# A change to a kernel

A Trainium2 kernel in raw Bass. Each change is traced through the code before it is run; then its result is given, and at the end why.

## The inputs

From the reference program:

~~~python
kernel_name = 'mk_adaln_attn_ffn_d1_seqx_r8_685fd6'
~~~

The reference program's inputs, by name, type and shape:

~~~text
x: float32 [128, 32, 256]
cond_2048: float32 [128, 256]
L0_cond_W_ih: float32 [256, 768]
L0_cond_W_hh: float32 [256, 768]
L0_cond_b_ih: float32 [768]
L0_cond_b_hh: float32 [768]
L0_attn_Wq: float32 [256, 256]
L0_attn_bq: float32 [256]
L0_attn_Wk: float32 [256, 256]
L0_attn_bk: float32 [256]
L0_attn_Wv: float32 [256, 256]
L0_attn_bv: float32 [256]
L0_attn_Wo: float32 [256, 256]
L0_attn_bo: float32 [256]
L0_cond2_coupling: float32 [256, 256]
L0_cond2_bias: float32 [256]
L0_ffn_w_gate: float32 [832, 256]
L0_ffn_w_up: float32 [832, 256]
L0_ffn_w_down: float32 [256, 832]
~~~

## The kernel

This version passes the check below. Parts that the changes do not touch are left out, as marked.

~~~python
import math
from contextlib import ExitStack
import concourse.bass as bass
from concourse import mybir
F32 = mybir.dt.float32
BF16 = mybir.dt.bfloat16
FP16 = mybir.dt.float16
F32R = mybir.dt.float32r
ALU = mybir.AluOpType
ACT = mybir.ActivationFunctionType
X = mybir.AxisListType.X
T = 32
B = 128
NI = 832
NK = 7
DT = 0.01
EPSILON = 0.08
ALPHA = 0.7
BETA = 0.8
CLAMP = 20.0
HALF = 1536.0
MAGIC = 12582912.0 + 0x6600
TINY = 1e-5
def bulk_units():
    first = [("gi", 0, m) for m in range(6)]
    at_step = []
    for t in range(T):
        n, i = divmod(t, 2)
        here = [("gi", n + 1, 3 * i + m) for m in range(3)] if n < 15 else []
        here += [("qk", n - 1, 2 * i + m) for m in range(2)] if n > 0 else []
        at_step.append(here)
    last = [("qk", 15, i) for i in range(4)]
    number = {u: i for i, u in enumerate(first + sum(at_step, []) + last)}
    return first, at_step, last, number
def build(nc, xT, condT, wih, whh, bih, bhh, wq, wk, wv, wo, bqkvo, coupT, cbias, wgT, wuT, wdT, out):
    c = DT / 2
    K1 = EPSILON * c
    A = K1 * BETA
    SH = ALPHA / BETA
    n2 = 1 - A + A * A
    n3 = 1 - 2 * A * n2
    U = 3 / K1
# ... lines 43 to 50 left out
    with ExitStack() as ctx:
        def sb(name, shape, dt=F32):
            return ctx.enter_context(nc.sbuf_tensor(name, shape, dt))
        def sem(name):
            return ctx.enter_context(nc.semaphore(name))
        PS = ctx.enter_context(nc.psum_tensor("PS", [128, 8, 512], F32))
        x_s = sb("x_s", [128, 2, T * B])
# ... lines 58 to 60 left out
        cond = sb("cond", [128, 2, B])
# ... lines 62 to 67 left out
        ba = sb("ba", [128, 4, 2])
        cb = sb("cb", [128, 2])
# ... lines 70 to 72 left out
        wsum = sb("wsum", [128, 4])
        wmean = sb("wmean", [128, 4])
        wscale = sb("wscale", [128, 4])
        big = sb("big", [128, 8256])
        kp = lambda d: d.rearrange("(k p) n -> p k n", p=128)
        halves = lambda a: a.rearrange("p (k n) -> p k n", k=2)
        two = lambda a: a.rearrange("p (m n) -> p m n", m=2)
        raw = lambda a: a.bitcast(F32R)
        flat = lambda a: a.rearrange("p k n -> p (k n)")
# ... lines 82 to 91 left out
        w_src = [stages[0][:, 0:2 * NI], stages[1][:, 0:2 * NI], stages[2]]
        w_dst = [flat(wg_q), flat(wu_q), flat(wd_q)]
# ... lines 94 to 102 left out
        PR, PN, PZ = PS[:, 0, 0:256], PS[:, 1, 0:256], PS[:, 2, 0:256]
        cut = lambda at, n: halves(part[:, at:at + n])
        v_hi, v_lo = ([cut(at, 1024), cut(at + 2048, 1024)] for at in (0, 1024))
        wv_hi, wv_lo, wo_hi, wo_lo = cut(5120, 512), cut(5632, 512), cut(8192, 512), cut(8704, 512)
        f_hi, f_lo = ([a] * 7 + [b] for a, b in ((cut(6144, 1024), v_hi[0]), (cut(7168, 1024), v_lo[0])))
        Vs = [big[:, 1024 * r:1024 * (r + 1)].rearrange("p (g n) -> p g n", g=4) for r in range(2)]
        PT = [big[:, 2048 + 2048 * r:4096 + 2048 * r].rearrange("p (u n) -> p u n", u=16) for r in range(2)]
        Sc, Sm, Ee, Pn = (big[:, 6144 + 512 * i:6656 + 512 * i].rearrange("p (u n) -> p u n", u=16)
                          for i in range(4))
        mx, sm, ri = (big[:, 8192 + 16 * i:8208 + 16 * i] for i in range(3))
        banks = PS[:, 0:4, :].rearrange("p g n -> p (g n)").rearrange("p (u n) -> p u n", u=16)
        feats = PS[:, 5:7, :].rearrange("p g n -> p (g n)").rearrange("p (g k n) -> p g k n", g=4, k=2)
        bc = lambda v: v.rearrange("p (u o) -> p u o", o=1).broadcast_to([128, 16, 32])
        quads = [slice(32 * j, 32 * j + 32) for j in range(4)]
        unit = lambda g, hd: (hd % 2) * 8 + g * 2 + hd // 2
        out_bank = lambda i, m: {(6, 1): 0, (7, 0): 1, (7, 1): 3}.get((i, m), 7)
        pos = [0]
        h_all = flat(h_s[:, :, :])
        areas = [h_all[:, 2240:4096], h_all[:, 5888:8192], flat(q_s[:, :, :]), big[:, :]]
        def take(n):
            if pos[0] + n > areas[0].shape[1]:
                areas.pop(0)
                pos[0] = 0
            at = pos[0]
            pos[0] += n
            return areas[0][:, at:at + n]
        coupU = halves(take(512))
        id_q1, id_s2, id_z3 = (take(128) for _ in range(3))
        qn = [take(256) for _ in range(2)]
        pn = [take(256) for _ in range(2)]
# ... lines 133 to 140 left out
        hf = take(NK * 128)
        sm_ = take(64)
        wvec = take(8)
        mag = take(2)
        qiT = halves(take(128).bitcast(BF16))
        hqT = take(NK * 64).bitcast(BF16).rearrange("p (k n) -> p k n", k=NK)
        bfh = lambda bank, a, n: PS[:, bank, a:a + n // 2].bitcast(FP16)
# ... lines 148 to 151 left out
        drive = k_s[:, 0, 1792:3840].rearrange("p (r k n) -> p r k n", r=2, k=2)
        I_at = lambda t: drive[:, t // 4 % 2, :, t % 4 * B:(t % 4 + 1) * B]
        x1n = [k_s[:, 1, 1792 + 256 * r:2048 + 256 * r] for r in range(2)]
        by416 = lambda a: a.rearrange("p (s n) -> p s n", s=2)
        q_at = lambda i, a, n=1: sm_[:, 8 * (i % 4) + a:8 * (i % 4) + a + n]
        h_at = lambda i, a, n=1: sm_[:, 32 + 8 * (i % 4) + a:32 + 8 * (i % 4) + a + n]
        wide = lambda a, n: a.broadcast_to([128, n])
# ... lines 159 to 162 left out
        ld_b, ld_whh, ld_cond, ld_ba, ld_wqk, ld_wv, ld_cb = (
            sem(n) for n in ("ld_b", "ld_whh", "ld_cond", "ld_ba", "ld_wqk", "ld_wv", "ld_cb"))
# ... lines 165 to 174 left out
        s_wv, s_vs0, s_wo, s_zero, s_vhi, s_split = (
            sem(n) for n in ("s_wv", "s_vs0", "s_wo", "s_zero", "s_vhi", "s_split"))
        s_S, s_Vp, s_pv, s_o = sem("s_S"), sem("s_Vp"), sem("s_pv"), sem("s_o")
        s_V, s_sc, s_e, s_fhi = sem("s_V"), sem("s_sc"), sem("s_e"), sem("s_fhi")
        s_mx, s_sm, s_sum, s_ri, s_P, s_PT, s_F, s_add = (
            sem(n) for n in ("s_mx", "s_sm", "s_sum", "s_ri", "s_P", "s_PT", "s_F", "s_add"))
        s_wz, s_abs, s_wsum, s_wmean, s_wrec, s_wup, s_wlow, s_wq, s_wd = (
            sem(n) for n in ("s_wz", "s_abs", "s_wsum", "s_wmean", "s_wrec", "s_wup", "s_wlow", "s_wq", "s_wd"))
        s_q0, s_cb, s_mag, s_cp = sem("s_q0"), sem("s_cb"), sem("s_mag"), sem("s_cp")
        s_x1t, s_x1k, s_dr = sem("s_x1t"), sem("s_x1k"), sem("s_dr")
        s_th, s_sq, s_w, s_ps, s_next, s_seed = (sem(n) for n in ("s_th", "s_sq", "s_w", "s_ps", "s_next", "s_seed"))
# ... lines 186 to 190 left out
        s_red, s_tq, s_s1, s_hN, s_mxh, s_thh, s_s2, s_osc, s_out, s_wvec = (
            sem(n) for n in ("s_red", "s_tq", "s_s1", "s_hN", "s_mxh", "s_thh", "s_s2", "s_osc", "s_out", "s_wvec"))
# ... lines 193 to 196 left out
        def slot_free(e, u):
            if number[u] >= 5:
                kind, a, b = numbered[number[u] - 5]
                if kind == "gi":
                    e.wait_ge(s_gi, 6 * a + b + 1)
                else:
                    e.wait_ge(s_qk, 4 * a + b + 1)
# ... lines 204 to 242 left out
        def tensor(pe):
# ... lines 244 to 297 left out
            def scores(i):
                if i:
                    pe.wait_ge(s_sc, i)
                else:
                    pe.wait_ge(s_qk, 64)
                for g in range(4):
                    for hd in range(4):
                        a, kk, at, u = 64 * (hd % 2), hd // 2, (4 * i + g) * 128, unit(g, hd)
                        r = pe.matmul(PS[:, u // 4, u % 4 * 128:(u % 4 + 1) * 128], q_s[a:a + 64, kk, at:at + 128],
                                      k_s[a:a + 64, kk, at:at + 128], start=True, stop=True)
                r.then_inc(s_S, 1)
            def values(i, hf):
# ... lines 310 to 315 left out
                if (i, hf) != (0, 0):
                    pe.wait_ge(s_V, 2 * i + hf)
                for g in (2 * hf, 2 * hf + 1):
                    passes = [(x[:, k, g * 128:(g + 1) * 128], w[:, k, :]) for k in range(2)
# ... lines 320 to 323 left out
                r.then_inc(s_Vp, 1)
            def feats_of(i):
                pe.wait_ge(s_V, 2 * i + 2)
                if i:
                    pe.wait_ge(s_F, i)
                pe.wait_ge(s_PT, i + 1)
                for g in range(4):
                    for hd in range(4):
                        a, off = 64 * (hd % 2), ((g % 2) * 2 + hd // 2) * 128
                        r = pe.matmul(PS[a:a + 64, 5 + g // 2, off:off + 128], Vs[i % 2][:, g, hd * 64:(hd + 1) * 64],
                                      PT[i % 2][:, unit(g, hd), :], start=True, stop=True)
                r.then_inc(s_pv, 1)
            def weight_sum(w):
                pe.wait_ge(s_abs, w + 1)
                pe.matmul(PS[:, 7, w:w + 1], ones[:, :], wsum[:, w:w + 1], start=True, stop=True).then_inc(s_wsum, 1)
            def project(i, m):
                bank, ms = out_bank(i, m), slice(m * 128, (m + 1) * 128)
                if (i, m) == (0, 0):
                    pe.wait_ge(s_wo, 2)
                elif m == 0 and i in (3, 4, 5):
                    pe.wait_ge(s_wmean, i - 2)
                elif bank == 7:
                    pe.wait_ge(s_add, 2 * i + m)
                else:
                    pe.wait_ge(s_sc, 8)
                pe.wait_ge(s_F, i + 1)
                passes = [(w[:, k, ms], x[:, k, :]) for k in range(2)
                          for w, x in ((wo_lo, f_hi[i]), (wo_hi, f_lo[i]), (wo_hi, f_hi[i]))]
                for n, (w, x) in enumerate(passes):
                    r = pe.matmul(PS[:, bank, :], raw(w), raw(x), start=n == 0, stop=n == 5)
                r.then_inc(s_o, 1)
            for i in range(10):
                if i < 8:
# ... lines 357 to 360 left out
                if i >= 2:
                    if i in (5, 6, 7):
                        pe.wait_ge(s_add, 2 * (i - 2))
                        weight_sum(i - 5)
                    project(i - 2, 0)
# ... lines 366 to 371 left out
            def add(m, w, x):
                return pe.matmul(PS[:, m, 0:128], w, x, start=False, stop=True, skip_group_check=True)
            def coupled(slot, scale=None, x=None):
                pe.wait_ge(s_seed, 2 * slot + 1)
                pe.wait_ge(s_th, 2 * slot + 1)
                add(0, coupU[:, 0, 0:128], cm(th, 0))
                pe.wait_ge(s_seed, 2 * slot + 2)
                add(1, coupU[:, 0, 128:256], cm(th, 0))
                pe.wait_ge(s_th, 2 * slot + 2)
                for m in range(2):
                    r = add(m, coupU[:, 1, m * 128:(m + 1) * 128], cm(th, 1))
                    if x is not None:
                        r = add(m, scale, cm(x, m))
                    r.then_inc(s_ps, 1)
            pe.wait_ge(s_cp, 4)
            for t in range(T + 4):
# ... lines 388 to 413 left out
                if 0 <= t - 3 < T:
                    i = t - 3
                    if i:
                        pe.wait_ge(s_osc, i)
                        pe.wait_ge(s_x1k, i)
                    else:
                        pe.wait_ge(s_wd, 2)
                    pe.wait_ge(s_hqT, i + 1)
                    for k in range(NK):
                        r = pe.matmul(po, hqT[0:pk[k], k, :], wd_q[0:pk[k], k, :], start=k == 0, stop=k == NK - 1)
# ... lines 424 to 461 left out
        def scalar(ac):
            def gi_out(u):
                kind, n, m = u
                if n == 0 and m == 0:
                    ac.wait_ge(s_bg, 2)
                ac.wait_ge(s_bulk, number[u] + 1)
                ac.activation(gi[:, n % 2, m, :], bulk_bank(u), ACT.Identity, bias=bg[:, m:m + 1]).then_inc(s_gi, 1)
# ... lines 469 to 486 left out
            def keep_values(i, hf):
                if i >= 2 and hf == 0:
                    ac.wait_ge(s_pv, i - 1)
                ac.wait_ge(s_Vp, 2 * i + hf + 1)
                ac.activation(Vs[i % 2][:, 2 * hf:2 * hf + 2, :].rearrange("p g n -> p (g n)"), PS[:, 4, :],
                              ACT.Copy).then_inc(s_V, 1)
            def keep_scores(i):
                if i:
                    ac.wait_ge(s_sm, i)
                else:
                    ac.wait_ge(s_hb, T)
                ac.wait_ge(s_S, i + 1)
                for r in quads:
                    o = ac.activation(Sc[r], banks[r, :, r], ACT.Copy, scale=0.5)
                o.then_inc(s_sc, 1)
            def keep_feats(i):
                four = lambda a, kk: a[:, kk, :].rearrange("p (g n) -> p g n", g=4)
                if 0 < i < 7:
                    ac.wait_ge(s_o, 2 * i)
                ac.wait_ge(s_pv, i + 1)
                for kk in range(2):
                    o = ac.activation(raw(four(f_hi[i], kk)), feats[:, :, kk, :], ACT.Identity,
                                      bias=ba[:, 2, kk:kk + 1])
                o.then_inc(s_fhi, 1)
            def weight_abs(w):
                ac.wait_ge(ld_wd if w == 2 else ld_w[w], 32 if w == 2 else 16)
                if w == 1:
                    ac.wait_ge(s_Vp, 8)
                if w == 2:
                    ac.wait_ge(s_wz, 1)
                    ac.wait_ge(s_Vp, 10)
                ac.activation(w_dst[w], w_src[w], ACT.Abs, accum_out=wsum[:, w:w + 1]).then_inc(s_abs, 1)
            for i in range(9):
                if i == 8:
                    keep_feats(7)
                if i < 8:
                    keep_scores(i)
                    keep_values(i, 0)
                    if i:
                        ac.wait_ge(s_P, i)
                    ac.wait_ge(s_sm, i + 1)
                    ac.activation(Ee, Sm, ACT.Exp).then_inc(s_e, 1)
                    if 4 <= i < 7:
                        weight_abs(i - 4)
                    keep_values(i, 1)
                if 1 <= i < 8:
                    keep_feats(i - 1)
            def drive_block(n, k):
                ac.activation(drive[:, n % 2, k, :], x_s[:, k, n * 512:(n + 1) * 512], ACT.Identity,
                              bias=cb[:, k:k + 1], scale=U).then_inc(s_dr, 1)
            def stage(slot):
                s = slot % 4
                src = qn[slot // 4 % 2] if s == 0 else qs[s - 1]
                for m in range(2):
                    if slot == 0:
                        ac.wait_ge(s_q0, 1)
                    elif s == 0:
                        ac.wait_ge(s_q, slot // 2 - 1 + m)
                    else:
                        ac.wait_ge(s_next, 2 * slot - 1 + m)
                    ac.activation(cm(th, m), cm(src, m), ACT.Tanh).then_inc(s_th, 1)
                ac.activation(sqP, src, ACT.Square, scale=math.sqrt(cube[s])).then_inc(s_sq, 1)
            ac.wait_ge(s_cb, 1)
            ac.wait_ge(s_add, 16)
            for k in range(2):
                drive_block(0, k)
            for t in range(T + 4):
                rk = t < T
                if rk:
                    stage(4 * t)
                if 0 <= t - 3 < T:
                    i = t - 3
                    ac.wait_ge(s_s2, i + 1)
                    ac.activation(hf[:, 0:NI], hN[i % 2], ACT.Identity, scale=h_at(i, 4), bias=mag[:, 0:1]).then_inc(s_hf, 1)
                if rk:
                    stage(4 * t + 1)
                if 0 <= t - 1 < T:
                    i = t - 1
                    if i == 0:
                        ac.wait_ge(s_mag, 2)
                    ac.wait_ge(s_s1, i + 1)
                    ac.activation(qf, pq, ACT.Identity, scale=q_at(i, 4), bias=mag[:, 0:1]).then_inc(s_qf, 1)
                if 0 <= t - 3 < T:
                    ac.wait_ge(s_turnh, t - 2)
# ... lines 571 to 591 left out
                if 0 <= t - 1 < T:
                    i = t - 1
                    ac.wait_ge(s_tq, i + 1)
                    ac.wait_ge(s_gate, i + 1)
                    ac.activation(by416(sg), pg, ACT.Silu, scale=q_at(i, 2)).then_inc(s_sg, 1)
                if 0 <= t - 3 < T:
                    i = t - 3
                    if i >= 2:
                        ac.wait_ge(s_st[i % 2], 16 * (i // 2))
                    ac.wait_ge(s_down, i + 1)
                    ac.wait_ge(s_x1t, min(i + 2, T))
                    ac.activation(ob[i % 2], po, ACT.Copy, scale=h_at(i, 2)).then_inc(s_osc, 1)
        def vector(ve):
            ve.wait_ge(ld_b, 32)
            ve.tensor_tensor(bg[:, 0:4], bi[:, 0:4], bh[:, 0:4], ALU.add).then_inc(s_bg, 1)
            ve.tensor_copy(bg[:, 4:6], bi[:, 4:6]).then_inc(s_bg, 1)
            for i in range(3):
                ve.wait_ge(ld_wih[i], 16)
            ve.tensor_copy(raw(wih_hi), wih_s).then_inc(s_wih, 1)
            ve.wait_ge(ld_x0[1], 32)
            ve.tensor_copy(raw(x_hi[1]), x_s[:, :, 256:512]).then_inc(s_x1, 1)
            ve.wait_ge(s_x1, 1)
            ve.tensor_tensor(raw(x_lo[1]), x_s[:, :, 256:512], x_hi[1], ALU.subtract).then_inc(s_x1, 1)
            ve.wait_ge(s_wih, 1)
            ve.tensor_tensor(raw(wih_lo), wih_s, wih_hi, ALU.subtract).then_inc(s_wih, 1)
            ve.wait_ge(ld_wqk, 32)
            ve.tensor_copy(raw(wqk_hi), wqk_s).then_inc(s_wqk, 1)
            ve.wait_ge(s_wqk, 1)
            ve.tensor_tensor(raw(wqk_lo), wqk_s, wqk_hi, ALU.subtract).then_inc(s_wqk, 1)
            def qk_out(u):
                kind, j, i = u
                w, m = divmod(i, 2)
                dst = (q_s, k_s)[w][:, m, :].rearrange("p (b t) -> p t b", t=T)[:, 2 * j:2 * j + 2, :]
                if j == 0 and i == 0:
                    ve.wait_ge(ld_ba, 16)
                ve.wait_ge(s_bulk, number[u] + 1)
                ve.tensor_scalar(dst, bulk_bank(u).rearrange("p (t b) -> p t b", t=2), ba[:, w, m:m + 1], None,
                                 ALU.add).then_inc(s_qk, 1)
# ... lines 630 to 686 left out
            def maximum(i):
                ve.wait_ge(s_sc, i + 1)
                ve.tensor_reduce(mx, Sc, X, ALU.max).then_inc(s_mx, 1)
                if i:
                    ve.wait_ge(s_e, i)
                ve.wait_ge(s_mx, i + 1)
                ve.tensor_tensor(Sm, Sc, bc(mx), ALU.subtract).then_inc(s_sm, 1)
            def normal(i):
                ve.wait_ge(s_e, i + 1)
                ve.tensor_reduce(sm, Ee, X, ALU.add).then_inc(s_sum, 1)
                ve.wait_ge(s_sum, i + 1)
                ve.reciprocal(ri, sm).then_inc(s_ri, 1)
                ve.wait_ge(s_ri, i + 1)
                ve.tensor_tensor(Pn, Ee, bc(ri), ALU.mult).then_inc(s_P, 1)
            def turn(i):
                if i < 2:
                    ve.wait_ge(s_zero, i + 1)
                else:
                    ve.wait_ge(s_pv, i - 1)
                ve.wait_ge(s_P, i + 1)
                for r in quads:
                    o = ve.transpose(PT[i % 2][r, :, r], Pn[r, :, :])
                o.then_inc(s_PT, 1)
            def keep_feats(i):
                four = lambda a, kk: a[:, kk, :].rearrange("p (g n) -> p g n", g=4)
                ve.wait_ge(s_fhi, i + 1)
                for kk in range(2):
                    o = ve.scalar_tensor_tensor(raw(four(f_lo[i], kk)), feats[:, :, kk, :], ba[:, 2, kk:kk + 1],
                                                four(f_hi[i], kk), ALU.add, ALU.subtract)
                o.then_inc(s_F, 1)
            def residual(i, m):
                xd = x_s[:, m, :].rearrange("p (t b) -> p t b", b=B)[:, :, 16 * i:16 * i + 16]
                ve.wait_ge(s_o, 2 * i + m + 1)
                ve.scalar_tensor_tensor(xd, PS[:, out_bank(i, m), :].rearrange("p (b t) -> p t b", t=T),
                                        ba[:, 3, m:m + 1], xd, ALU.add, ALU.add).then_inc(s_add, 1)
            def weight_mean(w):
                ve.wait_ge(s_wsum, w + 1)
                ve.tensor_scalar(wmean[:, w:w + 1], PS[:, 7, w:w + 1], 1.0 / (NI * 256), TINY, ALU.mult,
                                 ALU.max).then_inc(s_wmean, 1)
            def weight_scale(w):
                ve.wait_ge(s_wmean, w + 1)
                ve.reciprocal(wscale[:, w:w + 1], wmean[:, w:w + 1]).then_inc(s_wrec, 1)
                ve.wait_ge(s_wrec, w + 1)
                ve.tensor_scalar(w_dst[w], w_src[w], wscale[:, w:w + 1], 0.5, ALU.mult, ALU.is_gt).then_inc(s_wup, 1)
            def weight_lower(w):
                ve.wait_ge(s_wup, w + 1)
                ve.tensor_scalar(w_src[w], w_src[w], wscale[:, w:w + 1], -0.5, ALU.mult, ALU.is_lt).then_inc(s_wlow, 1)
            def weight_half(at):
                ve.wait_ge(s_wlow, 3)
                ve.tensor_tensor(w_dst[2][:, at:at + 896], w_dst[2][:, at:at + 896], w_src[2][:, at:at + 896],
                                 ALU.subtract).then_inc(s_wd, 1)
            for i in range(10):
                if i == 9:
                    condf = flat(cond[:, :, :])
                    ve.wait_ge(s_split, 7)
                    ve.wait_ge(s_S, 8)
                    ve.tensor_copy(qn[0], condf)
                    ve.tensor_scalar(pn[0], condf, SH, U, ALU.subtract, ALU.mult).then_inc(s_q0, 1)
                    ve.wait_ge(ld_cb, 16)
                    ve.tensor_scalar(cb[:, :], cb[:, :], SH, U, ALU.subtract, ALU.mult).then_inc(s_cb, 1)
                if i == 8:
                    keep_feats(7)
                if i in (5, 6, 7):
                    weight_mean(i - 5)
                if i < 8:
                    maximum(i)
                if i >= 2:
                    residual(i - 2, 0)
                if i < 8:
                    normal(i)
                if i >= 2:
                    residual(i - 2, 1)
                if i < 8:
                    turn(i)
                if 1 <= i < 8:
                    keep_feats(i - 1)
                if i == 5:
                    weight_scale(0)
                if i == 6:
                    weight_lower(0)
                if i == 7:
                    weight_scale(1)
                if i == 8:
                    weight_lower(1)
                if i == 3:
                    ve.wait_ge(s_Vp, 8)
                    ve.memset(stages[2][64:128, 1536:1792], 0.0).then_inc(s_wz, 1)
            ve.wait_ge(s_pv, 8)
            ve.memset(mag, MAGIC).then_inc(s_mag, 1)
            ve.memset(hf[:, NI:NK * 128], MAGIC).then_inc(s_mag, 1)
            ve.wait_ge(s_wmean, 3)
            ve.memset(wvec, 1.0 / 127.0).then_inc(s_wvec, 1)
            ve.wait_ge(s_wvec, 1)
            ve.tensor_scalar(wvec[:, 1:3], wmean[:, 0:2], 1.0 / 127.0, None, ALU.mult).then_inc(s_wvec, 1)
            ve.tensor_scalar(wvec[:, 4:5], wmean[:, 2:3], 1.0 / 127.0, None, ALU.mult).then_inc(s_wvec, 1)
            def seed_1(t):
                if t:
                    ve.wait_ge(s_p, t)
                else:
                    ve.wait_ge(s_add, 16)
                ve.wait_ge(s_dr, 2 * (t // 4) + 2)
                for m in range(2):
                    if t:
                        ve.wait_ge(s_next, 8 * t - 1 + m)
                    ve.tensor_tensor(PS[:, m, 0:128], I_at(t)[:, m], cm(pn[t % 2], m), ALU.subtract).then_inc(s_seed, 1)
            def seed_2(t):
                for m in range(2):
                    ve.wait_ge(s_next, 8 * t + 1 + m)
                    ve.scalar_tensor_tensor(PS[:, m, 0:128], cm(pn[t % 2], m), -(1 - A), I_at(t)[:, m], ALU.mult,
                                            ALU.add).then_inc(s_seed, 1)
            def seed_3(t):
                ve.wait_ge(s_W3, t + 1)
                for m in range(2):
                    ve.wait_ge(s_next, 8 * t + 3 + m)
                    ve.scalar_tensor_tensor(PS[:, m, 0:128], cm(qn[t % 2], m), (1 + 2 * A * kap) / (2 * c4), cm(W3, m),
                                            ALU.mult, ALU.add).then_inc(s_seed, 1)
            def seed_4(t):
                ve.wait_ge(s_dq, t + 1)
                ve.wait_ge(s_WZ, t + 1)
                for m in range(2):
                    ve.wait_ge(s_next, 8 * t + 5 + m)
                    ve.scalar_tensor_tensor(PS[:, m, 0:128], cm(dq, m), 1 / c4, cm(WZ, m), ALU.mult,
                                            ALU.add).then_inc(s_seed, 1)
            def cubic(slot, src):
                s = slot % 4
                ve.wait_ge(s_sq, slot + 1)
                ve.scalar_tensor_tensor(w_, sqP, cube[s] * own[s], src, ALU.subtract, ALU.mult).then_inc(s_w, 1)
            def nexts(slot, dst):
                ve.wait_ge(s_w, slot + 1)
                for m in range(2):
                    ve.wait_ge(s_ps, 2 * slot + m + 1)
                    ve.scalar_tensor_tensor(dst(m), PS[:, m, 0:128], of_ps[slot % 4], cm(w_, m), ALU.mult,
                                            ALU.subtract).then_inc(s_next, 1)
            for t in range(T + 4):
                q = qn[t % 2]
                rk = t < T
                def product(i, g):
                    at = slice(g * 416, (g + 1) * 416)
                    ve.scalar_tensor_tensor(hN[i % 2][:, at], pg[:, g], q_at(i, 3), sg[:, at], ALU.mult,
                                            ALU.mult).then_inc(s_hN, 1)
                if rk:
                    seed_1(t)
# ... lines 829 to 834 left out
                if 0 <= t - 1 < T:
                    i = t - 1
                    ve.wait_ge(s_turnq, i + 1)
                    ve.tensor_reduce(q_at(i, 0), pq, X, ALU.max, apply_absolute_value=True).then_inc(s_red, 1)
                if rk:
                    cubic(4 * t, q)
                if 0 <= t - 1 < T:
                    ve.wait_ge(s_red, t)
                    if t == 1:
                        ve.wait_ge(s_wvec, 3)
                    ve.scalar_tensor_tensor(q_at(i, 1, 3), wide(q_at(i, 0), 3), TINY, wvec[:, 0:3], ALU.max,
                                            ALU.mult).then_inc(s_tq, 1)
                if rk:
                    nexts(4 * t, lambda m: cm(qs[0], m))
# ... lines 849 to 851 left out
                    ve.wait_ge(s_tq, t)
                    ve.reciprocal(q_at(t - 1, 4), q_at(t - 1, 1)).then_inc(s_s1, 1)
                if t == 0:
                    weight_scale(2)
                if t < T - 1:
                    ve.wait_ge(s_t1, t + 1)
                    ve.wait_ge(s_next, 8 * t + 2)
                    ve.scalar_tensor_tensor(t2, t1, horner[1], qs[0], ALU.mult, ALU.add).then_inc(s_t2, 1)
                if 0 <= t - 2 < T:
                    product(t - 2, 1)
# ... lines 862 to 864 left out
                if rk:
                    seed_3(t)
                if t == 0:
                    weight_lower(2)
                if 0 <= t - 2 < T:
                    i = t - 2
                    ve.wait_ge(s_hN, 2 * i + 2)
                    ve.tensor_reduce(h_at(i, 0), hN[i % 2], X, ALU.max, apply_absolute_value=True).then_inc(s_mxh, 1)
                if rk:
                    cubic(4 * t + 2, qs[1])
                if 0 <= t - 2 < T:
                    ve.wait_ge(s_mxh, i + 1)
                    ve.scalar_tensor_tensor(h_at(i, 1, 2), wide(h_at(i, 0), 2), TINY, wvec[:, 3:5], ALU.max,
                                            ALU.mult).then_inc(s_thh, 1)
                if rk:
                    nexts(4 * t + 2, lambda m: cm(qs[2], m))
                if rk:
                    seed_4(t)
                if t == 0:
                    weight_half(0)
                if t < T - 1:
                    ve.wait_ge(s_t2, t + 1)
                    ve.wait_ge(s_next, 8 * t + 4)
                    ve.scalar_tensor_tensor(t3, t2, horner[2], qs[1], ALU.mult, ALU.add).then_inc(s_t3, 1)
                if 0 <= t - 2 < T:
                    ve.wait_ge(s_thh, i + 1)
                    ve.reciprocal(h_at(i, 4), h_at(i, 1)).then_inc(s_s2, 1)
                if t < T - 1:
                    ve.wait_ge(s_t3, t + 1)
                    ve.wait_ge(s_next, 8 * t + 6)
                    ve.scalar_tensor_tensor(t4, t3, horner[3], qs[2], ALU.mult, ALU.add).then_inc(s_t4, 1)
                if rk:
                    cubic(4 * t + 3, qs[2])
                    nexts(4 * t + 3, lambda m: PS[:, m, 128:256])
                    for m in range(2):
                        ve.wait_ge(s_next, 8 * t + 7 + m)
                        ve.tensor_scalar(cm(qn[(t + 1) % 2], m), PS[:, m, 128:256], CLAMP, -CLAMP, ALU.min,
                                         ALU.max).then_inc(s_q, 1)
                if t == 0:
                    weight_half(896)
        def gpsimd(po_):
            po_.memset(ones[:, :], 1.0).then_inc(s_const, 1)
            po_.memset(ident[:, :], 0.0).then_inc(s_const, 1)
# ... lines 908 to 930 left out
            for i in range(9):
                if i < 7:
                    src, hi, lo = h_s[:, :, (i + 1) * 512:(i + 2) * 512], v_hi[(i + 1) % 2], v_lo[(i + 1) % 2]
                    if i:
                        po_.wait_ge(s_Vp, 2 * i)
                    po_.tensor_copy(raw(hi), src).then_inc(s_vhi, 1)
                    po_.wait_ge(s_vhi, i + 1)
                    po_.tensor_tensor(raw(lo), src, hi, ALU.subtract).then_inc(s_split, 1)
                if i == 6:
                    po_.wait_ge(s_wlow, 1)
                    po_.tensor_tensor(w_dst[0], w_dst[0], w_src[0], ALU.subtract).then_inc(s_wq, 1)
                if i == 8:
                    po_.wait_ge(ld_coup, 16)
                    po_.wait_ge(s_Vp, 16)
                    po_.tensor_scalar(coupU, coup, U, 0.0, ALU.mult, ALU.add).then_inc(s_cp, 1)
                    for dst, f in ((id_q1, (1 - kap) / c4), (id_s2, -kap / c4), (id_z3, (2 - 2 * kap) / c4)):
                        po_.tensor_scalar(dst, ident[:, :], f, 0.0, ALU.mult, ALU.add).then_inc(s_cp, 1)
                    po_.wait_ge(s_wlow, 2)
                    po_.tensor_tensor(w_dst[1], w_dst[1], w_src[1], ALU.subtract).then_inc(s_wq, 1)
            for t in range(T + 4):
                p, q = pn[t % 2], qn[t % 2]
                if t < T:
                    if t:
                        po_.wait_ge(s_p, t)
                    else:
                        po_.wait_ge(s_q0, 1)
                    if t < T - 1:
                        po_.tensor_scalar(v1, p, horner[0], 0.0, ALU.mult, ALU.add).then_inc(s_v1, 1)
                    po_.tensor_scalar(u3, p, -n2, 0.0, ALU.mult, ALU.add).then_inc(s_u3, 1)
                    po_.wait_ge(s_seed, 8 * t + 2)
                    if t < T - 1:
                        if t:
                            po_.wait_ge(s_q, 2 * t)
                        po_.wait_ge(s_v1, t + 1)
                        po_.tensor_tensor(t1, v1, q, ALU.add).then_inc(s_t1, 1)
                    po_.tensor_scalar(uz, p, -n3, 0.0, ALU.mult, ALU.add).then_inc(s_uz, 1)
                    if t < T - 1:
                        po_.wait_ge(s_t2, t + 1)
                    else:
                        po_.wait_ge(s_seed, 8 * t + 4)
                    po_.wait_ge(s_dr, 2 * (t // 4) + 2)
                    po_.wait_ge(s_u3, t + 1)
                    po_.tensor_tensor(two(W3), two(u3), I_at(t), ALU.add).then_inc(s_W3, 1)
                    po_.tensor_tensor(dq, qs[0], q, ALU.subtract).then_inc(s_dq, 1)
                    po_.wait_ge(s_seed, 8 * t + 6)
                    po_.wait_ge(s_uz, t + 1)
                    po_.tensor_tensor(two(WZ), two(uz), I_at(t), ALU.add).then_inc(s_WZ, 1)
                if 0 <= t - 4 < T:
                    i = t - 4
                    po_.wait_ge(s_x1k, i + 1)
                    po_.wait_ge(s_osc, i + 1)
                    po_.tensor_tensor(ob[i % 2], ob[i % 2], x1n[i % 2], ALU.add).then_inc(s_out, 1)
                if t < T - 1:
                    po_.wait_ge(s_t4, t + 1)
# ... lines 985 to 992 left out
def kernel(x, cond_2048, L0_cond_W_ih, L0_cond_W_hh, L0_cond_b_ih, L0_cond_b_hh, L0_attn_Wq, L0_attn_bq,
# ... lines 994 to 999 left out
    def cols(b):
        return np.asarray(b).reshape(-1, 128).T
# ... lines 1002 to 1014 left out
    args = [nc.dram_tensor(k, v.shape, mb.dt.from_np(v.dtype), kind="ExternalInput").ap() for k, v in arrays.items()]
    out = nc.dram_tensor("out", (128, 32, 256), mb.dt.float32, kind="ExternalOutput").ap()
# ... lines 1017 to 1020 left out
~~~

## The check

Each version is built for the chip and then run in the instruction-level simulator with its race detector on. The run must end, and the outputs must be finite and agree with the reference within bounds. A version can fail by a data race, a semaphore race, a deadlock, NaN or inf, wrong values, a read of memory that it has not written, or a refusal by the build. The simulator fills memory that was never written with NaN and refuses most reads of bytes that still belong to an earlier tile. The race detector takes semaphore waits and drains, with what follows from them, as order. Queue order serves between TensorE's matmuls and transposes, except in the row-tile case below; on another engine it does not order a compute instruction's write after an earlier compute instruction's read, whatever the distance. It also counts as data races, when nothing orders them, two engines on one PSUM bank and 32-partition quadrant, reads included; two matmuls from different row tiles of one tiling mode into one bank and quadrant; and two Pool instructions in which different Q7 cores both read or both write the same 16 partitions, the cores being counted from each operand's start partition. A wait on an engine's compute instruction covers its earlier compute instructions. Most reads of SBUF or PSUM bytes last written under another tensor's name are refused, padding included.

## Change 1, to the kernel above

~~~diff
--- before.py
+++ after.py
@@ -73,6 +73,7 @@
         wsum = sb("wsum", [128, 4])
         wmean = sb("wmean", [128, 4])
         wscale = sb("wscale", [128, 4])
+        mag = sb("mag", [128, 2])
         big = sb("big", [128, 8256])
         kp = lambda d: d.rearrange("(k p) n -> p k n", p=128)
         halves = lambda a: a.rearrange("p (k n) -> p k n", k=2)
@@ -111,11 +112,11 @@
                           for i in range(4))
         mx, sm, ri = (big[:, 8192 + 16 * i:8208 + 16 * i] for i in range(3))
         banks = PS[:, 0:4, :].rearrange("p g n -> p (g n)").rearrange("p (u n) -> p u n", u=16)
-        feats = PS[:, 5:7, :].rearrange("p g n -> p (g n)").rearrange("p (g k n) -> p g k n", g=4, k=2)
+        feats = [PS[:, 5:7, :]] * 7 + [PS[:, 3:5, :]]
         bc = lambda v: v.rearrange("p (u o) -> p u o", o=1).broadcast_to([128, 16, 32])
         quads = [slice(32 * j, 32 * j + 32) for j in range(4)]
         unit = lambda g, hd: (hd % 2) * 8 + g * 2 + hd // 2
-        out_bank = lambda i, m: {(6, 1): 0, (7, 0): 1, (7, 1): 3}.get((i, m), 7)
+        out_bank = lambda i, m: {(5, 1): 2, (6, 1): 0, (7, 0): 1, (7, 1): 2}.get((i, m), 7)
         pos = [0]
         h_all = flat(h_s[:, :, :])
         areas = [h_all[:, 2240:4096], h_all[:, 5888:8192], flat(q_s[:, :, :]), big[:, :]]
@@ -141,7 +142,6 @@
         hf = take(NK * 128)
         sm_ = take(64)
         wvec = take(8)
-        mag = take(2)
         qiT = halves(take(128).bitcast(BF16))
         hqT = take(NK * 64).bitcast(BF16).rearrange("p (k n) -> p k n", k=NK)
         bfh = lambda bank, a, n: PS[:, bank, a:a + n // 2].bitcast(FP16)
@@ -152,6 +152,7 @@
         drive = k_s[:, 0, 1792:3840].rearrange("p (r k n) -> p r k n", r=2, k=2)
         I_at = lambda t: drive[:, t // 4 % 2, :, t % 4 * B:(t % 4 + 1) * B]
         x1n = [k_s[:, 1, 1792 + 256 * r:2048 + 256 * r] for r in range(2)]
+        drive_done = lambda t: 2 * (t // 4) + 4 if t else 2
         by416 = lambda a: a.rearrange("p (s n) -> p s n", s=2)
         q_at = lambda i, a, n=1: sm_[:, 8 * (i % 4) + a:8 * (i % 4) + a + n]
         h_at = lambda i, a, n=1: sm_[:, 32 + 8 * (i % 4) + a:32 + 8 * (i % 4) + a + n]
@@ -178,8 +179,8 @@
         s_V, s_sc, s_e, s_fhi = sem("s_V"), sem("s_sc"), sem("s_e"), sem("s_fhi")
         s_mx, s_sm, s_sum, s_ri, s_P, s_PT, s_F, s_add = (
             sem(n) for n in ("s_mx", "s_sm", "s_sum", "s_ri", "s_P", "s_PT", "s_F", "s_add"))
-        s_wz, s_abs, s_wsum, s_wmean, s_wrec, s_wup, s_wlow, s_wq, s_wd = (
-            sem(n) for n in ("s_wz", "s_abs", "s_wsum", "s_wmean", "s_wrec", "s_wup", "s_wlow", "s_wq", "s_wd"))
+        s_wz, s_abs, s_wsum, s_wmean, s_wrec, s_wrnd, s_wtop, s_wq, s_wd = (
+            sem(n) for n in ("s_wz", "s_abs", "s_wsum", "s_wmean", "s_wrec", "s_wrnd", "s_wtop", "s_wq", "s_wd"))
         s_q0, s_cb, s_mag, s_cp = sem("s_q0"), sem("s_cb"), sem("s_mag"), sem("s_cp")
         s_x1t, s_x1k, s_dr = sem("s_x1t"), sem("s_x1k"), sem("s_dr")
         s_th, s_sq, s_w, s_ps, s_next, s_seed = (sem(n) for n in ("s_th", "s_sq", "s_w", "s_ps", "s_next", "s_seed"))
@@ -324,13 +325,15 @@
                 r.then_inc(s_Vp, 1)
             def feats_of(i):
                 pe.wait_ge(s_V, 2 * i + 2)
-                if i:
-                    pe.wait_ge(s_F, i)
+                if i == 7:
+                    pe.wait_ge(s_sc, 8)
+                elif i:
+                    pe.wait_ge(s_F, 2 * i)
                 pe.wait_ge(s_PT, i + 1)
                 for g in range(4):
                     for hd in range(4):
-                        a, off = 64 * (hd % 2), ((g % 2) * 2 + hd // 2) * 128
-                        r = pe.matmul(PS[a:a + 64, 5 + g // 2, off:off + 128], Vs[i % 2][:, g, hd * 64:(hd + 1) * 64],
+                        a = 64 * (hd % 2)
+                        r = pe.matmul(feats[i][a:a + 64, hd // 2, g * 128:(g + 1) * 128], Vs[i % 2][:, g, hd * 64:(hd + 1) * 64],
                                       PT[i % 2][:, unit(g, hd), :], start=True, stop=True)
                 r.then_inc(s_pv, 1)
             def weight_sum(w):
@@ -342,15 +345,19 @@
                     pe.wait_ge(s_wo, 2)
                 elif m == 0 and i in (3, 4, 5):
                     pe.wait_ge(s_wmean, i - 2)
+                elif (i, m) == (6, 0):
+                    pe.wait_ge(s_add, 11)
+                elif (i, m) == (7, 1):
+                    pe.wait_ge(s_add, 12)
                 elif bank == 7:
                     pe.wait_ge(s_add, 2 * i + m)
                 else:
                     pe.wait_ge(s_sc, 8)
-                pe.wait_ge(s_F, i + 1)
-                passes = [(w[:, k, ms], x[:, k, :]) for k in range(2)
-                          for w, x in ((wo_lo, f_hi[i]), (wo_hi, f_lo[i]), (wo_hi, f_hi[i]))]
-                for n, (w, x) in enumerate(passes):
-                    r = pe.matmul(PS[:, bank, :], raw(w), raw(x), start=n == 0, stop=n == 5)
+                for k in range(2):
+                    pe.wait_ge(s_F, 2 * i + k + 1)
+                    passes = [(w[:, k, ms], x[:, k, :]) for w, x in ((wo_lo, f_hi[i]), (wo_hi, f_lo[i]), (wo_hi, f_hi[i]))]
+                    for n, (w, x) in enumerate(passes):
+                        r = pe.matmul(PS[:, bank, :], raw(w), raw(x), start=k == 0 and n == 0, stop=k == 1 and n == 2)
                 r.then_inc(s_o, 1)
             for i in range(10):
                 if i < 8:
@@ -417,7 +424,7 @@
                         pe.wait_ge(s_osc, i)
                         pe.wait_ge(s_x1k, i)
                     else:
-                        pe.wait_ge(s_wd, 2)
+                        pe.wait_ge(s_wd, 1)
                     pe.wait_ge(s_hqT, i + 1)
                     for k in range(NK):
                         r = pe.matmul(po, hqT[0:pk[k], k, :], wd_q[0:pk[k], k, :], start=k == 0, stop=k == NK - 1)
@@ -500,14 +507,12 @@
                     o = ac.activation(Sc[r], banks[r, :, r], ACT.Copy, scale=0.5)
                 o.then_inc(s_sc, 1)
             def keep_feats(i):
-                four = lambda a, kk: a[:, kk, :].rearrange("p (g n) -> p g n", g=4)
                 if 0 < i < 7:
                     ac.wait_ge(s_o, 2 * i)
                 ac.wait_ge(s_pv, i + 1)
                 for kk in range(2):
-                    o = ac.activation(raw(four(f_hi[i], kk)), feats[:, :, kk, :], ACT.Identity,
-                                      bias=ba[:, 2, kk:kk + 1])
-                o.then_inc(s_fhi, 1)
+                    ac.activation(raw(f_hi[i][:, kk, :]), feats[i][:, kk, :], ACT.Identity,
+                                  bias=ba[:, 2, kk:kk + 1]).then_inc(s_fhi, 1)
             def weight_abs(w):
                 ac.wait_ge(ld_wd if w == 2 else ld_w[w], 32 if w == 2 else 16)
                 if w == 1:
@@ -516,12 +521,20 @@
                     ac.wait_ge(s_wz, 1)
                     ac.wait_ge(s_Vp, 10)
                 ac.activation(w_dst[w], w_src[w], ACT.Abs, accum_out=wsum[:, w:w + 1]).then_inc(s_abs, 1)
+            def weight_round(w):
+                if w == 0:
+                    ac.wait_ge(s_mag, 1)
+                ac.wait_ge(s_wrec, w + 1)
+                ac.activation(w_src[w], w_src[w], ACT.Identity, scale=wscale[:, w:w + 1],
+                              bias=mag[:, 0:1]).then_inc(s_wrnd, 1)
             for i in range(9):
                 if i == 8:
                     keep_feats(7)
                 if i < 8:
                     keep_scores(i)
                     keep_values(i, 0)
+                    if i in (5, 6):
+                        weight_round(i - 5)
                     if i:
                         ac.wait_ge(s_P, i)
                     ac.wait_ge(s_sm, i + 1)
@@ -531,8 +544,8 @@
                     keep_values(i, 1)
                 if 1 <= i < 8:
                     keep_feats(i - 1)
-            def drive_block(n, k):
-                ac.activation(drive[:, n % 2, k, :], x_s[:, k, n * 512:(n + 1) * 512], ACT.Identity,
+            def drive_block(n, k, a=0, b=512):
+                ac.activation(drive[:, n % 2, k, a:b], x_s[:, k, n * 512 + a:n * 512 + b], ACT.Identity,
                               bias=cb[:, k:k + 1], scale=U).then_inc(s_dr, 1)
             def stage(slot):
                 s = slot % 4
@@ -545,15 +558,21 @@
                     else:
                         ac.wait_ge(s_next, 2 * slot - 1 + m)
                     ac.activation(cm(th, m), cm(src, m), ACT.Tanh).then_inc(s_th, 1)
+                if slot == 0:
+                    ac.wait_ge(s_F, 16)
                 ac.activation(sqP, src, ACT.Square, scale=math.sqrt(cube[s])).then_inc(s_sq, 1)
-            ac.wait_ge(s_cb, 1)
-            ac.wait_ge(s_add, 16)
-            for k in range(2):
-                drive_block(0, k)
             for t in range(T + 4):
                 rk = t < T
                 if rk:
                     stage(4 * t)
+                if t == 0:
+                    weight_round(2)
+                    ac.wait_ge(s_cb, 1)
+                    ac.wait_ge(s_add, 16)
+                    for k in range(2):
+                        drive_block(0, k, 0, 128)
+                    for k in range(2):
+                        drive_block(0, k, 128, 512)
                 if 0 <= t - 3 < T:
                     i = t - 3
                     ac.wait_ge(s_s2, i + 1)
@@ -602,6 +621,7 @@
                     ac.wait_ge(s_x1t, min(i + 2, T))
                     ac.activation(ob[i % 2], po, ACT.Copy, scale=h_at(i, 2)).then_inc(s_osc, 1)
         def vector(ve):
+            ve.memset(mag[:, :], MAGIC).then_inc(s_mag, 1)
             ve.wait_ge(ld_b, 32)
             ve.tensor_tensor(bg[:, 0:4], bi[:, 0:4], bh[:, 0:4], ALU.add).then_inc(s_bg, 1)
             ve.tensor_copy(bg[:, 4:6], bi[:, 4:6]).then_inc(s_bg, 1)
@@ -708,12 +728,10 @@
                     o = ve.transpose(PT[i % 2][r, :, r], Pn[r, :, :])
                 o.then_inc(s_PT, 1)
             def keep_feats(i):
-                four = lambda a, kk: a[:, kk, :].rearrange("p (g n) -> p g n", g=4)
-                ve.wait_ge(s_fhi, i + 1)
                 for kk in range(2):
-                    o = ve.scalar_tensor_tensor(raw(four(f_lo[i], kk)), feats[:, :, kk, :], ba[:, 2, kk:kk + 1],
-                                                four(f_hi[i], kk), ALU.add, ALU.subtract)
-                o.then_inc(s_F, 1)
+                    ve.wait_ge(s_fhi, 2 * i + kk + 1)
+                    ve.scalar_tensor_tensor(raw(f_lo[i][:, kk, :]), feats[i][:, kk, :], ba[:, 2, kk:kk + 1],
+                                            f_hi[i][:, kk, :], ALU.add, ALU.subtract).then_inc(s_F, 1)
             def residual(i, m):
                 xd = x_s[:, m, :].rearrange("p (t b) -> p t b", b=B)[:, :, 16 * i:16 * i + 16]
                 ve.wait_ge(s_o, 2 * i + m + 1)
@@ -726,65 +744,58 @@
             def weight_scale(w):
                 ve.wait_ge(s_wmean, w + 1)
                 ve.reciprocal(wscale[:, w:w + 1], wmean[:, w:w + 1]).then_inc(s_wrec, 1)
-                ve.wait_ge(s_wrec, w + 1)
-                ve.tensor_scalar(w_dst[w], w_src[w], wscale[:, w:w + 1], 0.5, ALU.mult, ALU.is_gt).then_inc(s_wup, 1)
-            def weight_lower(w):
-                ve.wait_ge(s_wup, w + 1)
-                ve.tensor_scalar(w_src[w], w_src[w], wscale[:, w:w + 1], -0.5, ALU.mult, ALU.is_lt).then_inc(s_wlow, 1)
-            def weight_half(at):
-                ve.wait_ge(s_wlow, 3)
-                ve.tensor_tensor(w_dst[2][:, at:at + 896], w_dst[2][:, at:at + 896], w_src[2][:, at:at + 896],
-                                 ALU.subtract).then_inc(s_wd, 1)
-            for i in range(10):
-                if i == 9:
-                    condf = flat(cond[:, :, :])
-                    ve.wait_ge(s_split, 7)
-                    ve.wait_ge(s_S, 8)
-                    ve.tensor_copy(qn[0], condf)
-                    ve.tensor_scalar(pn[0], condf, SH, U, ALU.subtract, ALU.mult).then_inc(s_q0, 1)
-                    ve.wait_ge(ld_cb, 16)
-                    ve.tensor_scalar(cb[:, :], cb[:, :], SH, U, ALU.subtract, ALU.mult).then_inc(s_cb, 1)
-                if i == 8:
-                    keep_feats(7)
-                if i in (5, 6, 7):
+            def weight_top(w):
+                ve.wait_ge(s_wrnd, w + 1)
+                ve.tensor_scalar(w_dst[w], w_src[w], MAGIC, 1.0, ALU.subtract, ALU.min).then_inc(s_wtop, 1)
+            def weight_quant(w):
+                ve.wait_ge(s_wtop, w + 1)
+                ve.tensor_scalar(w_dst[w], w_dst[w], -1.0, None, ALU.max).then_inc(s_wd if w == 2 else s_wq, 1)
+            def start_values():
+                condf = flat(cond[:, :, :])
+                ve.wait_ge(s_split, 7)
+                ve.wait_ge(s_S, 8)
+                ve.tensor_copy(qn[0], condf)
+                ve.tensor_scalar(pn[0], condf, SH, U, ALU.subtract, ALU.mult).then_inc(s_q0, 1)
+                ve.wait_ge(ld_cb, 16)
+                ve.tensor_scalar(cb[:, :], cb[:, :], SH, U, ALU.subtract, ALU.mult).then_inc(s_cb, 1)
+                ve.memset(hf[:, NI:NK * 128], MAGIC).then_inc(s_mag, 1)
+                ve.memset(wvec, 1.0 / 127.0).then_inc(s_wvec, 1)
+                ve.wait_ge(s_wvec, 1)
+                ve.tensor_scalar(wvec[:, 1:3], wmean[:, 0:2], 1.0 / 127.0, None, ALU.mult).then_inc(s_wvec, 1)
+                ve.tensor_scalar(wvec[:, 4:5], wmean[:, 2:3], 1.0 / 127.0, None, ALU.mult).then_inc(s_wvec, 1)
+            for i in range(8):
+                if i >= 5:
                     weight_mean(i - 5)
-                if i < 8:
-                    maximum(i)
-                if i >= 2:
+                    weight_scale(i - 5)
+                maximum(i)
+                if 2 <= i < 7:
                     residual(i - 2, 0)
-                if i < 8:
-                    normal(i)
-                if i >= 2:
+                normal(i)
+                if 2 <= i < 7:
                     residual(i - 2, 1)
-                if i < 8:
-                    turn(i)
-                if 1 <= i < 8:
+                turn(i)
+                if i >= 1:
                     keep_feats(i - 1)
-                if i == 5:
-                    weight_scale(0)
-                if i == 6:
-                    weight_lower(0)
-                if i == 7:
-                    weight_scale(1)
-                if i == 8:
-                    weight_lower(1)
                 if i == 3:
                     ve.wait_ge(s_Vp, 8)
                     ve.memset(stages[2][64:128, 1536:1792], 0.0).then_inc(s_wz, 1)
-            ve.wait_ge(s_pv, 8)
-            ve.memset(mag, MAGIC).then_inc(s_mag, 1)
-            ve.memset(hf[:, NI:NK * 128], MAGIC).then_inc(s_mag, 1)
-            ve.wait_ge(s_wmean, 3)
-            ve.memset(wvec, 1.0 / 127.0).then_inc(s_wvec, 1)
-            ve.wait_ge(s_wvec, 1)
-            ve.tensor_scalar(wvec[:, 1:3], wmean[:, 0:2], 1.0 / 127.0, None, ALU.mult).then_inc(s_wvec, 1)
-            ve.tensor_scalar(wvec[:, 4:5], wmean[:, 2:3], 1.0 / 127.0, None, ALU.mult).then_inc(s_wvec, 1)
+                if i == 6:
+                    weight_top(0)
+                    weight_quant(0)
+            residual(5, 0)
+            residual(5, 1)
+            start_values()
+            weight_top(1)
+            weight_quant(1)
+            keep_feats(7)
+            residual(6, 0)
+            residual(6, 1)
             def seed_1(t):
                 if t:
                     ve.wait_ge(s_p, t)
                 else:
                     ve.wait_ge(s_add, 16)
-                ve.wait_ge(s_dr, 2 * (t // 4) + 2)
+                ve.wait_ge(s_dr, drive_done(t))
                 for m in range(2):
                     if t:
                         ve.wait_ge(s_next, 8 * t - 1 + m)
@@ -817,6 +828,9 @@
                     ve.wait_ge(s_ps, 2 * slot + m + 1)
                     ve.scalar_tensor_tensor(dst(m), PS[:, m, 0:128], of_ps[slot % 4], cm(w_, m), ALU.mult,
                                             ALU.subtract).then_inc(s_next, 1)
+            cubic(0, qn[0])
+            residual(7, 0)
+            residual(7, 1)
             for t in range(T + 4):
                 q = qn[t % 2]
                 rk = t < T
@@ -836,7 +850,7 @@
                     i = t - 1
                     ve.wait_ge(s_turnq, i + 1)
                     ve.tensor_reduce(q_at(i, 0), pq, X, ALU.max, apply_absolute_value=True).then_inc(s_red, 1)
-                if rk:
+                if 0 < t < T:
                     cubic(4 * t, q)
                 if 0 <= t - 1 < T:
                     ve.wait_ge(s_red, t)
@@ -852,7 +866,7 @@
                     ve.wait_ge(s_tq, t)
                     ve.reciprocal(q_at(t - 1, 4), q_at(t - 1, 1)).then_inc(s_s1, 1)
                 if t == 0:
-                    weight_scale(2)
+                    weight_top(2)
                 if t < T - 1:
                     ve.wait_ge(s_t1, t + 1)
                     ve.wait_ge(s_next, 8 * t + 2)
@@ -865,7 +879,7 @@
                 if rk:
                     seed_3(t)
                 if t == 0:
-                    weight_lower(2)
+                    weight_quant(2)
                 if 0 <= t - 2 < T:
                     i = t - 2
                     ve.wait_ge(s_hN, 2 * i + 2)
@@ -880,8 +894,6 @@
                     nexts(4 * t + 2, lambda m: cm(qs[2], m))
                 if rk:
                     seed_4(t)
-                if t == 0:
-                    weight_half(0)
                 if t < T - 1:
                     ve.wait_ge(s_t2, t + 1)
                     ve.wait_ge(s_next, 8 * t + 4)
@@ -900,8 +912,6 @@
                         ve.wait_ge(s_next, 8 * t + 7 + m)
                         ve.tensor_scalar(cm(qn[(t + 1) % 2], m), PS[:, m, 128:256], CLAMP, -CLAMP, ALU.min,
                                          ALU.max).then_inc(s_q, 1)
-                if t == 0:
-                    weight_half(896)
         def gpsimd(po_):
             po_.memset(ones[:, :], 1.0).then_inc(s_const, 1)
             po_.memset(ident[:, :], 0.0).then_inc(s_const, 1)
@@ -936,17 +946,12 @@
                     po_.tensor_copy(raw(hi), src).then_inc(s_vhi, 1)
                     po_.wait_ge(s_vhi, i + 1)
                     po_.tensor_tensor(raw(lo), src, hi, ALU.subtract).then_inc(s_split, 1)
-                if i == 6:
-                    po_.wait_ge(s_wlow, 1)
-                    po_.tensor_tensor(w_dst[0], w_dst[0], w_src[0], ALU.subtract).then_inc(s_wq, 1)
                 if i == 8:
                     po_.wait_ge(ld_coup, 16)
                     po_.wait_ge(s_Vp, 16)
                     po_.tensor_scalar(coupU, coup, U, 0.0, ALU.mult, ALU.add).then_inc(s_cp, 1)
                     for dst, f in ((id_q1, (1 - kap) / c4), (id_s2, -kap / c4), (id_z3, (2 - 2 * kap) / c4)):
                         po_.tensor_scalar(dst, ident[:, :], f, 0.0, ALU.mult, ALU.add).then_inc(s_cp, 1)
-                    po_.wait_ge(s_wlow, 2)
-                    po_.tensor_tensor(w_dst[1], w_dst[1], w_src[1], ALU.subtract).then_inc(s_wq, 1)
             for t in range(T + 4):
                 p, q = pn[t % 2], qn[t % 2]
                 if t < T:
@@ -968,7 +973,7 @@
                         po_.wait_ge(s_t2, t + 1)
                     else:
                         po_.wait_ge(s_seed, 8 * t + 4)
-                    po_.wait_ge(s_dr, 2 * (t // 4) + 2)
+                    po_.wait_ge(s_dr, drive_done(t))
                     po_.wait_ge(s_u3, t + 1)
                     po_.tensor_tensor(two(W3), two(u3), I_at(t), ALU.add).then_inc(s_W3, 1)
                     po_.tensor_tensor(dq, qs[0], q, ALU.subtract).then_inc(s_dq, 1)
~~~

### Trace

1. The hunks in order.
 - `mag` becomes its own [128,2] tensor, and its `take(2)` goes.
 - `feats` becomes a list: banks 5,6 for i<7, banks 3,4 for i=7.
 - `out_bank`: (5,1) and (7,1) go to bank 2, (6,0) stays in 7.
 - `drive_done(t)` is new. `s_wup`/`s_wlow` become `s_wrnd`/`s_wtop`.
 - `feats_of` and `project` get new waits. `s_F` and `s_fhi` now count two per unit.
 - The `s_wd` wait drops to 1.
 - Weight quantising becomes a ScalarE round plus VectorE clips.
 - Drive block 0 is split in four. `stage(0)` moves ahead of the `s_add` 16 wait.
 - The VectorE tail is reordered: `start_values`, early `cubic(0)`, late `residual(7)`. Pool loses its weight subtracts.

2. `mag`: who writes it before ScalarE reads it? VectorE's first instruction is `ve.memset(mag[:, :], MAGIC).then_inc(s_mag, 1)`. `weight_round(0)` waits `s_mag` 1. The second increment is the `hf` memset, so the later `ac.wait_ge(s_mag, 2)` still covers both. `mag` itself is 8 bytes a partition, and the full total cannot be formed.

3. `feats` layout. The new write is `feats[i][a:a+64, hd//2, g*128:(g+1)*128]`, so bank index is kk and column is g*128+n. The readers use `feats[i][:, kk, :]` into `f_hi[i][:, kk, :]`, 512 columns in g order. The old `four` view gave the same g-major destination. Every matmul here has start and stop set, so clearing bits in a bank loses no partial sum.

4. Does the split of kk make ScalarE and VectorE meet in a bank? ScalarE reads bank 5 (kk=0), increments `s_fhi` to 2i+1, then reads bank 6. VectorE waits `2*i + kk + 1` and reads bank 5 during that. The Trainium skill, on PSUM, makes bank and quadrant the unit of collision, and these are two banks. For i=7 they are 3 and 4. The pair is clean.

5. Rewriting the feats banks. `feats_of(1)` waits `s_F` 2, both reads of unit 0; `feats_of(6)` waits 12. `feats_of(7)` waits `s_sc` 8 (bank 3 read by `keep_scores(7)`) and `s_V` 16 (bank 4 read by `keep_values(7,1)`). Earlier TensorE writes to these banks precede those reads. Closed.

6. `project`. k=0 waits `s_F` 2i+1, k=1 waits 2i+2; start only at k=0,n=0, stop only at k=1,n=2. Order of summation is unchanged. For f reuse, `ac.wait_ge(s_o, 2 * i)` still guards units 1 to 6. Unit 7 uses `v_hi[0]`/`v_lo[0]`, last read by `values(6)`, before `s_pv` 8 in TensorE order.

7. Output banks one by one.
 - (5,0): bank 7, waits `s_wmean` 3, and `weight_sum(2)` before it waited `s_add` 10, which is residual(4,1).
 - (5,1): bank 2, else branch, `s_sc` 8.
 - (6,0): bank 7, `s_add` 11 is residual(5,0).
 - (6,1): bank 0, and (7,0): bank 1, both `s_sc` 8.
 - (7,1): bank 2, `s_add` 12 is residual(5,1), its previous reader.
 All readers are covered.

8. Can (5,1) waiting `s_sc` 8 in TensorE trip 7 deadlock? `scores(7)` sits in left-out lines; the opening `if i < 8:` block before the projects is where it would be, but its text is unseen. `keep_scores(7)` needs `s_sm` 7 and `s_S` 8. ScalarE's previous item, `keep_feats(5)`, needs `s_o` 10 and `s_pv` 6, neither behind (5,1). Nothing printed forms a cycle.

9. VectorE trip 7: `weight_mean(2)` waits `s_wsum` 3; TensorE's `weight_sum(2)` needs `s_add` 10 (VectorE trip 6) and `s_abs` 3 (ScalarE trip 6). Then maximum, normal, turn, and `keep_feats(6)`, which needs ScalarE's `s_o` 12 wait, so project(5,1), with `s_F` 12 from trip 6. No residual(5) is required. Then residual(5,·) gives `s_add` 11 and 12.

10. ScalarE `weight_round(0)` in trip 5 needs `s_wrec` 1, at the top of VectorE trip 5; that needs `s_abs` 1 from ScalarE trip 4 and `s_add` 6 from VectorE trip 4. Trip 6 is the same one unit later. `weight_top(0)` in trip 6 needs `s_wrnd` 1. No cycle.

11. Does `weight_round` overwrite `w_src` while `weight_abs` on the same queue still reads it? The chain `s_abs` → `s_wsum` → `s_wmean` → `s_wrec` orders it. `weight_top` waits `s_wrnd`, and `weight_quant` waits `s_wtop`. `s_wq` still reaches 2; `s_wd` reaches 1, which TensorE now asks.

12. Values: MAGIC is 12582912+26112=12609024, even and between 2^23 and 2^24, so adding it rounds to integers, ties to even. The Trainium skill says ScalarE's affine is one fused multiply-add in fp32. Subtract MAGIC, min 1, max -1 gives the old ternary, with ±0.5 to 0 as strict comparisons did. Zero padding maps to 0.

13. `start_values` writes `hf` and `wvec` without the old `s_pv` 8. Could these lie in `big`, still holding Vs and PT? Areas are 1856, 2304, 8192, then `big`. coupU 512, ids 384, qn 512, pn[0] 256 fill 1664; pn[1] opens area 1. Lines 133–140 are left out, but the names used (fifteen 256-wide arrays, qf, two ob, sg and two hN at 832) come to about 7100, and `hf` 896 more, against 256+... up to 10496. This places `hf` in `q_s`, whose last readers are `scores`, covered by `s_S` 8. The estimate is not a proof.

14. `wvec` reads `wmean[:, 0:3]`: `weight_scale(2)` waited `s_wmean` 3 earlier on this queue. The memset is followed by its own `s_wvec` wait.

15. `stage(0)` early: th is written after `s_q0`, which follows `s_split` 7 and `s_S` 8, and after ScalarE's own `s_pv` 8 wait. `sqP` has a hidden address; its guard is `s_F` 16, which frees banks 3 to 6. If it were in bank 2 or 7, project(7,1) or (6,0) would meet it. Moving (7,1) off bank 3 fits `sqP` in 3, but the line is left out.

16. VectorE tail: `keep_feats(7)`, residual(6), `cubic(0)` waiting `s_sq` 1, which needs `s_F` 16 already given. Then residual(7) gives `s_add` 16. ScalarE, after `weight_round(2)` (`s_wrec` 3), waits it and writes drive. No cycle. `qn[0]` read by `cubic(0)` is ordered through `s_q0` and `s_sq`. The s_sq count stays one per slot.

17. Drive counts: block 0 adds 4, later blocks 2. `drive_done`: t=0 → 2, which is columns 0:128 of both k; t=1..3 → 4; t=4 → 6; t=31 → 18. Each equals 4+2n.

18. `seed_1(0)` writes banks 0 and 1 after `s_add` 16, so after residual(6,1) and (7,0). Bits there were set by full-width projects, as `add` with start=False needs.

19. Pool without `s_wlow`: v1 and u3 follow `s_q0`, the same cover as step 13. `s_cp` still reaches 4.

20. No fault follows from the printed lines. The riskiest new access is `sqP`, written by ScalarE before the last residuals, closed by `ac.wait_ge(s_F, 16)` if its bank is among 3 to 6; next is the early `hf` memset, closed by `ve.wait_ge(s_S, 8)`. The forecast is a pass, with a data race as the remaining risk.

Verdict before the run: it passes the check (chance of passing: 80 in 100).

### Result

The version passed the check. It also gave the right result on a Trainium2 chip.

## Why change 1 passed

A near version failed with a data race:

~~~text
PsumBankConflict: PSUM bank conflict (core 0): DVE READ(PS) and the earlier Activation READ(PS) both use PSUM bank 5, partitions 0-31, and nothing orders them: the earlier instruction is Activation instruction #272 and engine DVE is only synchronized with Activation instructions through #271.
Prior Instruction I-5467 : ACT Activation out=[dt.float32r@part_set+6656:[[9216, 128], [1, 512]]] in=[dt.float32@PS_set+2688:[[4096, 128], [256, 4], [1, 128]], dt.float32@ba_set+5:[[8, 128], [1, 1]], 1, 0] func=ActivationFunctionType.Identity  update:S[s_fhi]++1
[cut]
~~~

From that version to this one:

~~~diff
--- before.py
+++ after.py
@@ -113,6 +113,5 @@
         mx, sm, ri = (big[:, 8192 + 16 * i:8208 + 16 * i] for i in range(3))
         banks = PS[:, 0:4, :].rearrange("p g n -> p (g n)").rearrange("p (u n) -> p u n", u=16)
-        feats_in = lambda a: PS[:, a:a + 2, :].rearrange("p g n -> p (g n)").rearrange("p (g k n) -> p g k n", g=4, k=2)
-        feats = [feats_in(5)] * 7 + [feats_in(3)]
+        feats = [PS[:, 5:7, :]] * 7 + [PS[:, 3:5, :]]
         bc = lambda v: v.rearrange("p (u o) -> p u o", o=1).broadcast_to([128, 16, 32])
         quads = [slice(32 * j, 32 * j + 32) for j in range(4)]
@@ -335,5 +334,5 @@
                     for hd in range(4):
                         a = 64 * (hd % 2)
-                        r = pe.matmul(feats[i][a:a + 64, g, hd // 2], Vs[i % 2][:, g, hd * 64:(hd + 1) * 64],
+                        r = pe.matmul(feats[i][a:a + 64, hd // 2, g * 128:(g + 1) * 128], Vs[i % 2][:, g, hd * 64:(hd + 1) * 64],
                                       PT[i % 2][:, unit(g, hd), :], start=True, stop=True)
                 r.then_inc(s_pv, 1)
@@ -509,10 +508,9 @@
                 o.then_inc(s_sc, 1)
             def keep_feats(i):
-                four = lambda a, kk: a[:, kk, :].rearrange("p (g n) -> p g n", g=4)
                 if 0 < i < 7:
                     ac.wait_ge(s_o, 2 * i)
                 ac.wait_ge(s_pv, i + 1)
                 for kk in range(2):
-                    ac.activation(raw(four(f_hi[i], kk)), feats[i][:, :, kk, :], ACT.Identity,
+                    ac.activation(raw(f_hi[i][:, kk, :]), feats[i][:, kk, :], ACT.Identity,
                                   bias=ba[:, 2, kk:kk + 1]).then_inc(s_fhi, 1)
             def weight_abs(w):
@@ -731,9 +729,8 @@
                 o.then_inc(s_PT, 1)
             def keep_feats(i):
-                four = lambda a, kk: a[:, kk, :].rearrange("p (g n) -> p g n", g=4)
                 for kk in range(2):
                     ve.wait_ge(s_fhi, 2 * i + kk + 1)
-                    ve.scalar_tensor_tensor(raw(four(f_lo[i], kk)), feats[i][:, :, kk, :], ba[:, 2, kk:kk + 1],
-                                            four(f_hi[i], kk), ALU.add, ALU.subtract).then_inc(s_F, 1)
+                    ve.scalar_tensor_tensor(raw(f_lo[i][:, kk, :]), feats[i][:, kk, :], ba[:, 2, kk:kk + 1],
+                                            f_hi[i][:, kk, :], ALU.add, ALU.subtract).then_inc(s_F, 1)
             def residual(i, m):
                 xd = x_s[:, m, :].rearrange("p (t b) -> p t b", b=B)[:, :, 16 * i:16 * i + 16]
~~~

The place where the near version broke is `keep_feats`. ScalarE now increments `s_fhi` after each `kk`, and VectorE waits `2*i + kk + 1`. So VectorE reads half 0 while ScalarE may still be reading half 1, and only the PSUM layout keeps them apart.

`feats = [PS[:, 5:7, :]] * 7 + [PS[:, 3:5, :]]`, with the matmul output at `feats[i][a:a + 64, hd // 2, g * 128:(g + 1) * 128]`, gives each `kk` a whole bank: 5 and 6, or 3 and 4 for the last unit.

The near version kept the finer semaphore on the interleaved view. In its message ScalarE's input starts at 2688 = 5·512 + 128, with step 256 and count 4. The blocks at 2688 and 2944 lie in bank 5, those at 3200 and 3456 in bank 6, so this is the `kk` = 1 read. VectorE was ordered only through #271, likely the `kk` = 0 activation; its own read is likely the `kk` = 0 one, in the same two banks.

The rule is in the message and in the Trainium skill's PSUM page: two engines on one bank and quadrant must be ordered, even read against read. The kernel before the change had the interleaved view too; there `o.then_inc(s_fhi, 1)` came only after both halves.

The trace in hindsight. The forecast was right. Step 4 decided it: it named the concurrent reads, placed them in banks 5 and 6 or 3 and 4, and applied the bank and quadrant rule; step 3 supplied the layout.

Step 17 is false in "Each equals 4+2n": at t=0 `drive_done` gives 2, not 4, which suffices because the first two increments cover columns 0:128.

Steps 8, 13 and 15 rested on left-out lines: the place of `scores(7)`, the addresses behind `take`, and the bank of `sqP`. Step 13 was an estimate. Step 20 named `sqP` and the early `hf` memset as the riskiest accesses and did not list the bank split, where the near version failed. The pass settles in the simulator the doubts over `sqP` and the early `hf` memset; the chip run gave the right result.

To carry over. When one semaphore increment over several PSUM reads is split so that a second engine starts earlier, list the banks each part touches. Parts that interleave within a bank and quadrant collide, when nothing orders them, even when both engines only read.
